# A change to a kernel

A Trainium2 kernel in Tile for eight cores. Each change is traced through the code before it is run; then its result is given, and at the end why.

## The inputs

From the reference program:

~~~python
kernel_name = 'mk_adj_preln_d1_adj_128_a03a24'
_drawn_inputs = setup_float32
def setup_float32(seed: int = 0):
    np.random.seed(seed)
    _w = jnp.asarray
    def _rec_inputs():
        import jax
        import jax.numpy as jnp
        _gk = jax.random.key(0)
        x = -0.000929 + 1 * jax.random.normal(jax.random.fold_in(_gk, 1), (8192, 128), jnp.float32)
        _a = jax.random.bernoulli(jax.random.fold_in(_gk, 2), 0.000976562, (8192, 8192))
        _a = jnp.logical_or(_a, jnp.eye(8192, dtype=bool))
        _af = _a.astype(jnp.float32)
        _af = _af * jax.random.uniform(jax.random.fold_in(_gk, 3), (8192, 8192), jnp.float32, 0.05, 1e+09)
        adj = _af
        return x, adj
    x, adj = _rec_inputs()
    def _L0_gnn_setup():
        import jax, jax.numpy as jnp
        import numpy as np
        N, F_IN, F_OUT, H = (8192, 128, 128, 4)
        NEG = -1000000000.0
        key = jax.random.key(0)
        k1, k2, k3, k4, k5 = jax.random.split(key, 5)
        x = jax.random.normal(k1, (N, F_IN), dtype=jnp.float32)
        edge = jax.random.uniform(k2, (N, N)) < 0.05
        mask = jnp.where(edge, 0.0, NEG).astype(jnp.float32)
        def xavier(k, shape, fan_in, fan_out):
            lim = float(np.sqrt(6.0 / (fan_in + fan_out)))
            return jax.random.uniform(k, shape, minval=-lim, maxval=lim, dtype=jnp.float32)
        W = xavier(k3, (H, F_IN, F_OUT), F_IN, F_OUT)
        a_src = xavier(k4, (H, F_OUT), F_OUT, 1)
        a_tgt = xavier(k5, (H, F_OUT), F_OUT, 1)
        return {'x': x, 'mask': mask, 'W': W, 'a_src': a_src, 'a_tgt': a_tgt}
    _L0_gnn_all = _L0_gnn_setup()
    _L0_gnn_in = {k: v for k, v in _L0_gnn_all.items() if k in ('W', 'a_src', 'a_tgt', )}
    del _L0_gnn_all
    return {
        "x": x,
        "adj": adj,
        "L0_gnn_W": _L0_gnn_in["W"],
        "L0_gnn_a_src": _L0_gnn_in["a_src"],
        "L0_gnn_a_tgt": _L0_gnn_in["a_tgt"],
    }
def setup_float32(seed=0):
    import zlib
    import numpy as np
    out = dict(_drawn_inputs(seed))
    spreads = {}
    factors = {}
    for name, (base, spread) in spreads.items():
        noise = np.random.default_rng([zlib.crc32(name.encode()), seed]).standard_normal(out[name].shape)
        drawn = base * np.exp(spread * noise) if base else spread * noise
        out[name] = jnp.asarray(drawn.astype(out[name].dtype))
    for name, factor in factors.items():
        out[name] = (out[name] * factor).astype(out[name].dtype)
    return out
def setup_inputs():
    return {k: jnp.asarray(v).astype(jnp.bfloat16) for k, v in setup_float32(0).items()}
~~~

## The kernel

This version passes the check below.

~~~python
from contextlib import ExitStack
from concourse import mybir, masks
import concourse.bass as bass
from concourse.kernels.custom_comms.mesh import tile_mesh_allgather_device
dt = mybir.dt
AF = mybir.ActivationFunctionType
ALU = mybir.AluOpType
AX = mybir.AxisListType
GROUPS = [list(range(8))]
NC = 8
RT = 8
H = 4
BW = 112
SW = 64
def input_shard_spec():
    rows = ("core_a", "core_b", "hbm")
    return {"x": (rows, None), "adj": (rows, None)}
SIZES0 = (8,) * 8
SIZES1 = (8,) * 7 + (4, 2, 2)
LAG = 2
def is_v(ps, j, hh):
    return ((2 * j + hh) * 3) % 10 >= 3
def kernel(tc, ins, outs):
    nc = tc.nc
    f32, bf, f16 = dt.float32, dt.bfloat16, dt.float16
    x, adj = ins["x"], ins["adj"]
    Wd, asd, atd = ins["L0_gnn_W"], ins["L0_gnn_a_src"], ins["L0_gnn_a_tgt"]
    out = outs[0]
    with (
        tc.sbuf_pool(name="const", bufs=1) as cp,
        tc.sbuf_pool(name="work", bufs=2) as wp,
        tc.psum_pool(name="xps", bufs=2) as xp,
        tc.psum_pool(name="accps", bufs=1) as accp,
        ExitStack() as stack,
    ):
        prostack = ExitStack()
        pr = prostack.enter_context(tc.sbuf_pool(name="pro", bufs=1))
        xj = pr.tile([128, RT, 128], bf, name="xj")
        xo = cp.tile([128, RT, 128], bf, name="xo")
        wsb = cp.tile([128, H, 128], bf, name="wsb")
        abc = pr.tile([128, 2 * H, 128], bf, name="abc")
        nc.sync.dma_start(out=xj[:], in_=x[:, :].rearrange("(b p) f -> p b f", p=128))
        nc.scalar.dma_start(out=wsb[:], in_=Wd[:, :, :].rearrange("h f o -> f h o"))
        nc.scalar.dma_start(out=abc[:, 0:H, :], in_=asd[:, :].unsqueeze(0).to_broadcast([128, H, 128]))
        nc.scalar.dma_start(out=abc[:, H:2 * H, :], in_=atd[:, :].unsqueeze(0).to_broadcast([128, H, 128]))
        nc.sync.dma_start(out=xo[:], in_=x[:, :].rearrange("(p b) f -> p b f", p=128))
        adjt = [cp.tile([128, 10, 1024], bf, name=f"adj{k}") for k in range(2)]
        def load_adj(g):
            t = adjt[g % 2]
            c = g % NC
            cols = slice(c * 1024, c * 1024 + 1024)
            for hf in range(2):
                r0 = hf * 512
                nc.sync.dma_start(
                    out=t[0:BW, hf * 5:hf * 5 + 4, :],
                    in_=adj[r0:r0 + 448, cols].rearrange("(b p) j -> p b j", p=BW),
                )
                nc.sync.dma_start(out=t[0:SW, hf * 5 + 4, :], in_=adj[r0 + 448:r0 + 512, cols])
            return t
        idf = pr.tile([128, 128], f32, name="idf")
        idb = cp.tile([128, 128], bf, name="idb")
        idh = cp.tile([128, 128], f16, name="idh")
        ones = pr.tile([128, 128], f32, name="ones")
        masks.make_identity(nc, idf[:])
        nc.vector.tensor_copy(out=idb[:], in_=idf[:])
        nc.vector.tensor_copy(out=idh[:], in_=idf[:])
        nc.vector.memset(ones[:], 1.0)
        onesb = pr.tile([1, 1024], bf, name="onesb")
        nc.vector.memset(onesb[:], 1.0)
        for k in range(2):
            nc.scalar.dma_start(out=adjt[k][BW:BW + 1, :, :], in_=onesb[:].unsqueeze(1).to_broadcast([1, 10, 1024]))
            for q in (4, 9):
                nc.scalar.dma_start(out=adjt[k][SW:SW + 1, q, :], in_=onesb[:])
        aug = cp.tile([128, H, 2, 512], bf, name="aug")
        nc.gpsimd.memset(aug[:], 0.0)
        nc.gpsimd.tensor_copy(
            out=aug[0:BW, :, :, 0:448].rearrange("p h s (b k) -> p (h s) b k", b=4),
            in_=idb[0:BW, 0:BW].unsqueeze(1).unsqueeze(1).to_broadcast([BW, 2 * H, 4, BW]),
        )
        nc.gpsimd.tensor_copy(
            out=aug[0:SW, :, :, 448:512].rearrange("p h s k -> p (h s) k"),
            in_=idb[0:SW, 0:SW].unsqueeze(1).to_broadcast([SW, 2 * H, SW]),
        )
        hpay = cp.tile([128, 1024], bf, name="hpay")
        stpay = cp.tile([128, 64], f32, name="stpay")
        pay0 = hpay[:]
        bst = pr.tile([128, RT, 6], f32, name="bst")
        mv = pr.tile([128, RT, 2], f32, name="mv")
        rstd = pr.tile([128, RT], f32, name="rstd")
        hn = pr.tile([128, RT, 128], bf, name="hn")
        for b in range(RT):
            nc.vector.bn_stats(out=bst[:, b, :], in_=xj[:, b, :])
        for b in range(RT):
            nc.vector.bn_aggr(out=mv[:, b, :], in_=bst[:, b, :])
        nc.vector.tensor_scalar(out=rstd[:], in0=mv[:, :, 1], scalar1=1e-5, scalar2=None, op0=ALU.add)
        nc.scalar.activation(rstd[:], rstd[:], AF.Sqrt)
        nc.vector.reciprocal(out=rstd[:], in_=rstd[:])
        warm = pr.tile([128, 1], f32, name="warm")
        nc.scalar.activation(warm[:], rstd[:, 0:1], AF.Exp, scale=0.0)
        for b in range(RT):
            nc.vector.tensor_scalar(out=hn[:, b, :], in0=xj[:, b, :], scalar1=mv[:, b, 0:1], scalar2=rstd[:, b:b + 1], op0=ALU.subtract, op1=ALU.mult)
        nc.vector.tensor_scalar(out=pay0, in0=hn[:].rearrange("p b f -> p (b f)"), scalar1=0.0, scalar2=None, op0=ALU.max)
        prod = pr.tile([128, H, 128], f32, name="prod")
        wst = pr.tile([128, 2 * H], f32, name="wst")
        wstb = pr.tile([128, 2 * H], bf, name="wstb")
        for k in range(2):
            nc.vector.tensor_tensor(out=prod[:], in0=wsb[:], in1=abc[:, k * H:(k + 1) * H, :], op=ALU.mult)
            nc.vector.tensor_reduce(out=wst[:, k * H:(k + 1) * H], in_=prod[:], op=ALU.add, axis=AX.X)
        nc.vector.tensor_copy(out=wstb[:], in_=wst[:])
        wrep = cp.tile([128, H, 128], bf, name="wrep")
        nc.vector.tensor_copy(out=wrep[:], in_=wst[:, 0:H].unsqueeze(2).to_broadcast([128, H, 128]))
        hT = cp.tile([128, 1024], bf, name="hT")
        hTp = xp.tile([128, 1024], bf, name="X")
        for b in range(RT):
            nc.tensor.transpose(hTp[:, b * 128:b * 128 + 128], pay0[:, b * 128:b * 128 + 128], idb[:])
        nc.vector.tensor_copy(out=hT[:], in_=hTp[:])
        stp = xp.tile([128, RT, 2 * H], f32, name="X")
        for b in range(RT):
            nc.tensor.matmul(stp[:, b, :], hT[:, b * 128:b * 128 + 128], wstb[:], start=(b == 0), stop=True, skip_group_check=True)
        nc.vector.tensor_copy(out=stpay[:], in_=stp[:].rearrange("p b k -> p (b k)"))
        all0 = cp.tile([128, NC, 1024], bf, name="all0")
        allst = cp.tile([128, NC, 64], f32, name="allst")
        tile_mesh_allgather_device(tc, allst[:], stpay[:], "R p f -> S p R f", replica_groups=GROUPS, stream="st")
        tile_mesh_allgather_device(tc, all0[:], hpay[:], "R p f -> S p R f", replica_groups=GROUPS, stream="h")
        s08 = cp.tile([128, H, 1024], f16, name="s08")
        smx = cp.tile([128, H], f32, name="smx")
        srow = cp.tile([1, 2, 2, 512], bf, name="srow")
        def score_rows(ps):
            for h in (2 * ps, 2 * ps + 1):
                sp = xp.tile([128, 1024], f32, name="X")
                for hf in range(2):
                    nc.tensor.matmul(sp[:, hf * 512:hf * 512 + 512], wrep[:, h, :], hT[:, hf * 512:hf * 512 + 512])
                nc.scalar.activation(s08[:, h, :], sp[:], AF.Copy, scale=0.8)
                nc.vector.tensor_scalar(out=srow[0:1, h % 2, :, :].rearrange("p s k -> p (s k)"), in0=sp[0:1, :], scalar1=0.2, scalar2=None, op0=ALU.mult)
                nc.vector.tensor_reduce(out=smx[:, h:h + 1], in_=sp[:], op=ALU.max, axis=AX.X)
            hs = slice(2 * ps, 2 * ps + 2)
            nc.scalar.dma_start(out=aug[BW:BW + 1, hs, :, 0:448], in_=srow[:, :, :, 0:448])
            nc.scalar.dma_start(out=aug[SW:SW + 1, hs, :, 448:512], in_=srow[:, :, :, 448:512])
        score_rows(0)
        NJ = NC * RT
        nthr = cp.tile([128, NJ, H], f32, name="nthr")
        base = cp.tile([128, NJ, H], f32, name="base")
        def thresholds(c0, c1, ps):
            n = (c1 - c0) * RT
            js = slice(c0 * RT, c1 * RT)
            hs = slice(2 * ps, 2 * ps + 2)
            tcol = allst[:, c0:c1, :].rearrange("p r (b k) -> p (r b) k", k=2 * H)[:, :, H + 2 * ps:H + 2 * ps + 2]
            zt = wp.tile([128, NJ, 2], f32, name="zt", bufs=1)
            nc.vector.tensor_scalar(out=nthr[:, js, hs], in0=tcol, scalar1=-0.8, scalar2=None, op0=ALU.mult)
            nc.vector.tensor_tensor(out=zt[:, 0:n, :], in0=tcol, in1=smx[:, hs].unsqueeze(1).to_broadcast([128, n, 2]), op=ALU.add)
            nc.vector.scalar_tensor_tensor(out=zt[:, 0:n, :], in0=zt[:, 0:n, :], scalar=0.2, in1=zt[:, 0:n, :], op0=ALU.mult, op1=ALU.max)
            nc.vector.tensor_tensor(out=base[:, js, hs], in0=tcol, in1=zt[:, 0:n, :], op=ALU.subtract)
        thresholds(0, 1, 0)
        prostack.close()
        wtp = stack.enter_context(tc.sbuf_pool(name="wts", bufs=17, reuse_waits="tile"))
        amax = cp.tile([128, NJ], f32, name="amax")
        racc = cp.tile([128, 1024], f32, name="racc")
        def col_max(g, t):
            c = g % NC
            t1 = wp.tile([128, 4, 1024], bf, name="t1", bufs=1)
            nc.vector.tensor_tensor(out=t1[0:BW], in0=t[0:BW, 0:4, :], in1=t[0:BW, 5:9, :], op=ALU.max)
            nc.vector.tensor_tensor(out=t1[0:BW, 0:2, :], in0=t1[0:BW, 0:2, :], in1=t1[0:BW, 2:4, :], op=ALU.max)
            nc.vector.tensor_tensor(out=t1[0:BW, 0, :], in0=t1[0:BW, 0, :], in1=t1[0:BW, 1, :], op=ALU.max)
            for k in (4, 9):
                nc.vector.tensor_tensor(out=t1[0:SW, 0, :], in0=t1[0:SW, 0, :], in1=t[0:SW, k, :], op=ALU.max)
            tp = xp.tile([128, RT, BW], bf, name="X")
            for b in range(RT):
                nc.tensor.transpose(tp[:, b, :], t1[0:BW, 0, b * 128:b * 128 + 128], idb[0:BW, 0:BW])
            js = slice(c * RT, c * RT + RT)
            nc.vector.tensor_reduce(out=amax[:, js], in_=tp[:], op=ALU.max, axis=AX.X)
        def open_group(ps, j0, n):
            js, hs = slice(j0, j0 + n), slice(2 * ps, 2 * ps + 2)
            bias = wp.tile([128, RT, 2], f32, name="bias")
            pay = wp.tile([128, 2, n, 2], f32, name="pay")
            nc.vector.tensor_tensor(out=bias[:, 0:n, :], in0=base[:, js, hs], in1=amax[:, js].unsqueeze(2).to_broadcast([128, n, 2]), op=ALU.subtract)
            nc.vector.tensor_scalar(out=pay[:, 0, 0:n, :], in0=bias[:, 0:n, :], scalar1=-1.0, scalar2=None, op0=ALU.mult)
            return bias, pay
        def tiles(ps, j, t, q, bias, pay):
            jt = j % RT
            w = wtp.tile([128, 2, 1024], bf, name="w")
            for hh in range(2):
                h = 2 * ps + hh
                X = xp.tile([128, 1024], f32, name="X")
                v = is_v(ps, j, hh)
                if not v:
                    y = wp.tile([128, 1024], f16, name="y", bufs=3)
                    nc.gpsimd.tensor_scalar(out=y[:], in0=s08[:, h, :], scalar1=60000.0, scalar2=nthr[:, j, h:h + 1], op0=ALU.min, op1=ALU.max)
                    for hf in range(2):
                        nc.tensor.matmul(X[:, hf * 512:hf * 512 + 512], idh[:], y[:, hf * 512:hf * 512 + 512], start=True, stop=True, skip_group_check=True)
                for hf in range(2):
                    for b in range(5):
                        k, n = (BW + 1, BW) if b < 4 else (SW + 1, SW)
                        o = hf * 512 + b * BW
                        nc.tensor.matmul(
                            X[:, o:o + n], t[0:k, hf * 5 + b, jt * 128:jt * 128 + 128], aug[0:k, h, hf, b * BW:b * BW + n],
                            start=(v and b == 0), stop=True, skip_group_check=True,
                        )
                src = X
                if v:
                    src = wp.tile([128, 1024], f32, name="xv", bufs=2)
                    nc.vector.scalar_tensor_tensor(out=src[:], in0=s08[:, h, :], scalar=nthr[:, j, h:h + 1], in1=X[:], op0=ALU.max, op1=ALU.add)
                nc.scalar.activation(w[:, hh, :], src[:], AF.Exp, bias=bias[:, q, hh:hh + 1], accum_out=pay[:, 1, q, hh:hh + 1])
            return w
        def send(n, pay):
            ev = wp.tile([128, NC, 2, n * 2], f32, name="ev")
            tile_mesh_allgather_device(
                tc, ev[:].rearrange("p r k q -> p r (k q)"), pay[:].rearrange("p k a b -> p (k a b)"),
                "R p f -> S p R f", replica_groups=GROUPS, stream="l",
            )
            return ev
        def receive(j0, n, pay, ev):
            Q = 2 * n
            mx = wp.tile([128, 2 * RT], f32, name="mx")
            d = wp.tile([128, NC + 1, 2 * RT], f32, name="d")
            el = wp.tile([128, NC, 2 * RT], f32, name="el")
            lg = wp.tile([128, 2 * RT], f32, name="lg")
            cc = wp.tile([128, 2 * RT], f32, name="cc")
            hc = wp.tile([128, RT, 2, 128], bf, name="hc")
            nc.vector.tensor_reduce(out=mx[:, 0:Q], in_=ev[:, :, 0, 0:Q].rearrange("p r q -> p q r"), op=ALU.max, axis=AX.X)
            nc.vector.tensor_tensor(out=d[:, 0:NC, 0:Q], in0=ev[:, :, 0, 0:Q], in1=mx[:, 0:Q].unsqueeze(1).to_broadcast([128, NC, Q]), op=ALU.subtract)
            nc.vector.tensor_tensor(out=d[:, NC, 0:Q], in0=pay[:, 0, :, :].rearrange("p a b -> p (a b)")[:, 0:Q], in1=mx[:, 0:Q], op=ALU.subtract)
            nc.scalar.activation(d[:, :, 0:Q], d[:, :, 0:Q], AF.Exp)
            nc.vector.tensor_tensor(out=el[:, :, 0:Q], in0=d[:, 0:NC, 0:Q], in1=ev[:, :, 1, 0:Q], op=ALU.mult)
            nc.vector.tensor_reduce(out=lg[:, 0:Q], in_=el[:, :, 0:Q].rearrange("p r q -> p q r"), op=ALU.add, axis=AX.X)
            nc.vector.reciprocal(out=lg[:, 0:Q], in_=lg[:, 0:Q])
            nc.vector.tensor_tensor(out=cc[:, 0:Q], in0=lg[:, 0:Q], in1=d[:, NC, 0:Q], op=ALU.mult)
            for q in range(n):
                c, jt = divmod(j0 + q, RT)
                for hh in range(2):
                    nc.gpsimd.tensor_scalar(
                        out=hc[:, q, hh, :], in0=all0[:, c, jt * 128:jt * 128 + 128],
                        scalar1=cc[:, 2 * q + hh:2 * q + hh + 1], scalar2=1.0, op0=ALU.mult, op1=ALU.mult,
                    )
            return hc
        acc = {}
        def main(ps, j, hcq, w):
            if ps not in acc:
                acc[ps] = accp.tile([128, 2, 1024], f32, name="acc")
            for hh in range(2):
                for hf in range(2):
                    nc.tensor.matmul(
                        acc[ps][:, hh, hf * 512:hf * 512 + 512], hcq[:, hh, :], w[:, hh, hf * 512:hf * 512 + 512],
                        start=(j == 0), stop=(j == NJ - 1),
                    )
        def finish(ps):
            for hh in range(2):
                h = 2 * ps + hh
                z = wp.tile([128, 1024], bf, name="z", bufs=1)
                nc.vector.tensor_copy(out=z[:], in_=acc[ps][:, hh, :])
                v = xp.tile([128, RT, 128], f32, name="X")
                for b in range(RT):
                    zb = z[:].rearrange("f (p b) -> f b p", b=RT)
                    hb = hT[:].rearrange("f (p b) -> f b p", b=RT)
                    nc.tensor.matmul(v[:, b, :], zb[:, b, :], wsb[:, h, :], start=(b % 4 == 0), stop=True, skip_group_check=True)
                    nc.tensor.matmul(v[:, b, :], hb[:, b, :], idb[:], start=False, stop=True, skip_group_check=True)
                vf = v[:].rearrange("p b o -> p (b o)")
                mn = wp.tile([128, 1024], f32, name="mn", bufs=1)
                nc.vector.tensor_scalar(out=mn[:], in0=vf, scalar1=0.0, scalar2=None, op0=ALU.min)
                nc.scalar.activation(mn[:], mn[:], AF.Exp)
                if h == 0:
                    nc.vector.scalar_tensor_tensor(out=racc[:], in0=vf, scalar=0.0, in1=mn[:], op0=ALU.max, op1=ALU.add)
                else:
                    nc.vector.scalar_tensor_tensor(out=mn[:], in0=vf, scalar=0.0, in1=mn[:], op0=ALU.max, op1=ALU.add)
                    nc.vector.tensor_tensor(out=racc[:], in0=racc[:], in1=mn[:], op=ALU.add)
        groups = []
        for ps in range(2):
            j0 = 0
            for n in (SIZES0 if ps == 0 else SIZES1):
                groups.append((ps, j0, n))
                j0 += n
        at = {0: load_adj(0), 1: load_adj(1)}
        col_max(0, at[0])
        todo = []
        pend = None
        first = True
        for gi, (ps, j0, n) in enumerate(groups):
            bias, pay = open_group(ps, j0, n)
            ws = []
            for q in range(n):
                j = j0 + q
                g = ps * NC + j // RT
                if pend is not None and q == min(LAG, n - 1):
                    pp, pj, pn, ppay, pev, pws = pend
                    hc = receive(pj, pn, ppay, pev)
                    todo += [(pp, pj + k, hc[:, k], pws[k]) for k in range(pn)]
                    pend = None
                rest = n - q
                for _ in range(-(-len(todo) // rest) if q >= min(LAG, n - 1) else 0):
                    main(*todo.pop(0))
                ws.append(tiles(ps, j, at[g], q, bias, pay))
                if j % RT == RT - 1 and g + 2 < 2 * NC:
                    at[g + 2] = load_adj(g + 2)
                if j % RT == 3 and ps == 0 and g + 1 < NC:
                    if first:
                        thresholds(1, NC, 0)
                        score_rows(1)
                        thresholds(0, NC, 1)
                        first = False
                    col_max(g + 1, at[g + 1])
            if ps == 1 and j0 == 0:
                finish(0)
            pend = (ps, j0, n, pay, send(n, pay), ws)
        pp, pj, pn, ppay, pev, pws = pend
        hc = receive(pj, pn, ppay, pev)
        for k in range(pn):
            main(pp, pj + k, hc[:, k], pws[k])
        finish(1)
        stack.close()
        fp = stack.enter_context(tc.sbuf_pool(name="finp", bufs=1, reuse_waits="tile"))
        res = cp.tile([128, 1024], bf, name="res")
        nc.vector.tensor_scalar(out=racc[:], in0=racc[:], scalar1=0.25, scalar2=-1.0, op0=ALU.mult, op1=ALU.add)
        nc.vector.tensor_tensor(out=res[:], in0=racc[:], in1=xo[:].rearrange("p b f -> p (b f)"), op=ALU.add)
        fin = fp.tile([128, NC, 1024], bf, name="fin")
        tile_mesh_allgather_device(tc, fin[:], res[:], "R p f -> S p R f", replica_groups=GROUPS)
        nc.sync.dma_start(out=out[:, :].rearrange("(r p b) f -> p r (b f)", r=NC, p=128), in_=fin[:])
~~~

## The check

Each version is built for the chip and then run in the instruction-level simulator with its race detector on. The run must end, and the outputs must be finite and agree with the reference within bounds. A version can fail by a data race, a semaphore race, a deadlock, NaN or inf, wrong values, a read of memory that it has not written, or a refusal by the build. The simulator fills memory that was never written with NaN and refuses most reads of bytes that still belong to an earlier tile. Tile gives a tile its slot at its first write; tiles of one tag take their slots in the order in which the code first writes them, while other ready work may be reordered; a deadlock over slots is found when the kernel is built.

## Change 1, to the kernel above

~~~diff
--- before.py
+++ after.py
@@ -15,11 +15,11 @@
 def input_shard_spec():
     rows = ("core_a", "core_b", "hbm")
     return {"x": (rows, None), "adj": (rows, None)}
-SIZES0 = (8,) * 8
-SIZES1 = (8,) * 7 + (4, 2, 2)
-LAG = 2
-def is_v(ps, j, hh):
-    return ((2 * j + hh) * 3) % 10 >= 3
+SIZES = ((16,) * 4, (16,) * 4, (16,) * 4, (16, 16, 16, 8, 4, 2, 2))
+LAG = 6
+NMAX = 16
+def is_v(h, j):
+    return (j * 3) % 10 >= 3
 def kernel(tc, ins, outs):
     nc = tc.nc
     f32, bf, f16 = dt.float32, dt.bfloat16, dt.float16
@@ -29,7 +29,7 @@
     with (
         tc.sbuf_pool(name="const", bufs=1) as cp,
         tc.sbuf_pool(name="work", bufs=2) as wp,
-        tc.psum_pool(name="xps", bufs=2) as xp,
+        tc.psum_pool(name="xps", bufs=3) as xp,
         tc.psum_pool(name="accps", bufs=1) as accp,
         ExitStack() as stack,
     ):
@@ -124,35 +124,35 @@
         tile_mesh_allgather_device(tc, all0[:], hpay[:], "R p f -> S p R f", replica_groups=GROUPS, stream="h")
         s08 = cp.tile([128, H, 1024], f16, name="s08")
         smx = cp.tile([128, H], f32, name="smx")
-        srow = cp.tile([1, 2, 2, 512], bf, name="srow")
-        def score_rows(ps):
-            for h in (2 * ps, 2 * ps + 1):
-                sp = xp.tile([128, 1024], f32, name="X")
-                for hf in range(2):
-                    nc.tensor.matmul(sp[:, hf * 512:hf * 512 + 512], wrep[:, h, :], hT[:, hf * 512:hf * 512 + 512])
-                nc.scalar.activation(s08[:, h, :], sp[:], AF.Copy, scale=0.8)
-                nc.vector.tensor_scalar(out=srow[0:1, h % 2, :, :].rearrange("p s k -> p (s k)"), in0=sp[0:1, :], scalar1=0.2, scalar2=None, op0=ALU.mult)
-                nc.vector.tensor_reduce(out=smx[:, h:h + 1], in_=sp[:], op=ALU.max, axis=AX.X)
-            hs = slice(2 * ps, 2 * ps + 2)
-            nc.scalar.dma_start(out=aug[BW:BW + 1, hs, :, 0:448], in_=srow[:, :, :, 0:448])
-            nc.scalar.dma_start(out=aug[SW:SW + 1, hs, :, 448:512], in_=srow[:, :, :, 448:512])
-        score_rows(0)
+        def score_row(h):
+            sp = xp.tile([128, 1024], f32, name="X")
+            for hf in range(2):
+                nc.tensor.matmul(sp[:, hf * 512:hf * 512 + 512], wrep[:, h, :], hT[:, hf * 512:hf * 512 + 512])
+            srow = wp.tile([1, 2, 512], bf, name="srow")
+            nc.vector.tensor_scalar(out=srow[0:1, :, :].rearrange("p s k -> p (s k)"), in0=sp[0:1, :], scalar1=0.2, scalar2=None, op0=ALU.mult)
+            nc.scalar.activation(s08[:, h, :], sp[:], AF.Copy, scale=0.8)
+            nc.vector.tensor_reduce(out=smx[:, h:h + 1], in_=sp[:], op=ALU.max, axis=AX.X)
+            nc.sync.dma_start(out=aug[BW:BW + 1, h, :, 0:448], in_=srow[:, :, 0:448])
+            nc.sync.dma_start(out=aug[SW:SW + 1, h, :, 448:512], in_=srow[:, :, 448:512])
+        score_row(0)
         NJ = NC * RT
-        nthr = cp.tile([128, NJ, H], f32, name="nthr")
-        base = cp.tile([128, NJ, H], f32, name="base")
-        def thresholds(c0, c1, ps):
+        nthr = cp.tile([128, H, NJ], f32, name="nthr")
+        base = cp.tile([128, H, NJ], f32, name="base")
+        def thresholds(c0, c1, h):
             n = (c1 - c0) * RT
             js = slice(c0 * RT, c1 * RT)
-            hs = slice(2 * ps, 2 * ps + 2)
-            tcol = allst[:, c0:c1, :].rearrange("p r (b k) -> p (r b) k", k=2 * H)[:, :, H + 2 * ps:H + 2 * ps + 2]
-            zt = wp.tile([128, NJ, 2], f32, name="zt", bufs=1)
-            nc.vector.tensor_scalar(out=nthr[:, js, hs], in0=tcol, scalar1=-0.8, scalar2=None, op0=ALU.mult)
-            nc.vector.tensor_tensor(out=zt[:, 0:n, :], in0=tcol, in1=smx[:, hs].unsqueeze(1).to_broadcast([128, n, 2]), op=ALU.add)
-            nc.vector.scalar_tensor_tensor(out=zt[:, 0:n, :], in0=zt[:, 0:n, :], scalar=0.2, in1=zt[:, 0:n, :], op0=ALU.mult, op1=ALU.max)
-            nc.vector.tensor_tensor(out=base[:, js, hs], in0=tcol, in1=zt[:, 0:n, :], op=ALU.subtract)
+            tcol = allst[:, c0:c1, :].rearrange("p r (b k) -> p r b k", k=2 * H)[:, :, :, H + h]
+            zt = wp.tile([128, NC, RT], f32, name="zt", bufs=1)
+            z = zt[:, c0:c1, :]
+            nv = nthr[:, h, js].rearrange("p (r b) -> p r b", b=RT)
+            bv = base[:, h, js].rearrange("p (r b) -> p r b", b=RT)
+            nc.vector.tensor_scalar(out=nv, in0=tcol, scalar1=-0.8, scalar2=None, op0=ALU.mult)
+            nc.vector.tensor_scalar(out=z, in0=tcol, scalar1=smx[:, h:h + 1], scalar2=None, op0=ALU.add)
+            nc.vector.scalar_tensor_tensor(out=z, in0=z, scalar=0.2, in1=z, op0=ALU.mult, op1=ALU.max)
+            nc.vector.tensor_tensor(out=bv, in0=tcol, in1=z, op=ALU.subtract)
         thresholds(0, 1, 0)
         prostack.close()
-        wtp = stack.enter_context(tc.sbuf_pool(name="wts", bufs=17, reuse_waits="tile"))
+        wtp = stack.enter_context(tc.sbuf_pool(name="wts", bufs=34, reuse_waits="tile"))
         amax = cp.tile([128, NJ], f32, name="amax")
         racc = cp.tile([128, 1024], f32, name="racc")
         def col_max(g, t):
@@ -168,143 +168,147 @@
                 nc.tensor.transpose(tp[:, b, :], t1[0:BW, 0, b * 128:b * 128 + 128], idb[0:BW, 0:BW])
             js = slice(c * RT, c * RT + RT)
             nc.vector.tensor_reduce(out=amax[:, js], in_=tp[:], op=ALU.max, axis=AX.X)
-        def open_group(ps, j0, n):
-            js, hs = slice(j0, j0 + n), slice(2 * ps, 2 * ps + 2)
-            bias = wp.tile([128, RT, 2], f32, name="bias")
-            pay = wp.tile([128, 2, n, 2], f32, name="pay")
-            nc.vector.tensor_tensor(out=bias[:, 0:n, :], in0=base[:, js, hs], in1=amax[:, js].unsqueeze(2).to_broadcast([128, n, 2]), op=ALU.subtract)
-            nc.vector.tensor_scalar(out=pay[:, 0, 0:n, :], in0=bias[:, 0:n, :], scalar1=-1.0, scalar2=None, op0=ALU.mult)
+        def open_group(h, j0, n):
+            js = slice(j0, j0 + n)
+            bias = wp.tile([128, NMAX], f32, name="bias")
+            pay = wp.tile([128, 2, n], f32, name="pay")
+            nc.vector.tensor_tensor(out=bias[:, 0:n], in0=base[:, h, js], in1=amax[:, js], op=ALU.subtract)
+            nc.vector.tensor_tensor(out=pay[:, 0, :], in0=amax[:, js], in1=base[:, h, js], op=ALU.subtract)
             return bias, pay
-        def tiles(ps, j, t, q, bias, pay):
+        def tile_y(h, j):
+            y = wp.tile([128, 1024], f16, name="y", bufs=3)
+            nc.vector.tensor_scalar(out=y[:], in0=s08[:, h, :], scalar1=nthr[:, h, j:j + 1], scalar2=None, op0=ALU.max)
+            return y
+        def tile_w(h, j, t, q, bias, pay, y):
             jt = j % RT
-            w = wtp.tile([128, 2, 1024], bf, name="w")
-            for hh in range(2):
-                h = 2 * ps + hh
-                X = xp.tile([128, 1024], f32, name="X")
-                v = is_v(ps, j, hh)
-                if not v:
-                    y = wp.tile([128, 1024], f16, name="y", bufs=3)
-                    nc.gpsimd.tensor_scalar(out=y[:], in0=s08[:, h, :], scalar1=60000.0, scalar2=nthr[:, j, h:h + 1], op0=ALU.min, op1=ALU.max)
-                    for hf in range(2):
-                        nc.tensor.matmul(X[:, hf * 512:hf * 512 + 512], idh[:], y[:, hf * 512:hf * 512 + 512], start=True, stop=True, skip_group_check=True)
+            w = wtp.tile([128, 1024], bf, name="w")
+            X = xp.tile([128, 1024], f32, name="X")
+            if y is not None:
                 for hf in range(2):
-                    for b in range(5):
-                        k, n = (BW + 1, BW) if b < 4 else (SW + 1, SW)
-                        o = hf * 512 + b * BW
-                        nc.tensor.matmul(
-                            X[:, o:o + n], t[0:k, hf * 5 + b, jt * 128:jt * 128 + 128], aug[0:k, h, hf, b * BW:b * BW + n],
-                            start=(v and b == 0), stop=True, skip_group_check=True,
-                        )
-                src = X
-                if v:
-                    src = wp.tile([128, 1024], f32, name="xv", bufs=2)
-                    nc.vector.scalar_tensor_tensor(out=src[:], in0=s08[:, h, :], scalar=nthr[:, j, h:h + 1], in1=X[:], op0=ALU.max, op1=ALU.add)
-                nc.scalar.activation(w[:, hh, :], src[:], AF.Exp, bias=bias[:, q, hh:hh + 1], accum_out=pay[:, 1, q, hh:hh + 1])
+                    nc.tensor.matmul(X[:, hf * 512:hf * 512 + 512], idh[:], y[:, hf * 512:hf * 512 + 512], start=True, stop=True, skip_group_check=True)
+            for hf in range(2):
+                for b in range(5):
+                    k, n = (BW + 1, BW) if b < 4 else (SW + 1, SW)
+                    o = hf * 512 + b * BW
+                    nc.tensor.matmul(
+                        X[:, o:o + n], t[0:k, hf * 5 + b, jt * 128:jt * 128 + 128], aug[0:k, h, hf, b * BW:b * BW + n],
+                        start=(y is None and b == 0), stop=True, skip_group_check=True,
+                    )
+            src = X
+            if y is None:
+                src = wp.tile([128, 1024], f32, name="xv", bufs=2)
+                nc.vector.scalar_tensor_tensor(out=src[:], in0=s08[:, h, :], scalar=nthr[:, h, j:j + 1], in1=X[:], op0=ALU.max, op1=ALU.add)
+            nc.scalar.activation(w[:], src[:], AF.Exp, bias=bias[:, q:q + 1], accum_out=pay[:, 1, q:q + 1])
             return w
         def send(n, pay):
-            ev = wp.tile([128, NC, 2, n * 2], f32, name="ev")
+            ev = wp.tile([128, NC, 2, n], f32, name="ev")
             tile_mesh_allgather_device(
-                tc, ev[:].rearrange("p r k q -> p r (k q)"), pay[:].rearrange("p k a b -> p (k a b)"),
+                tc, ev[:].rearrange("p r k q -> p r (k q)"), pay[:].rearrange("p k a -> p (k a)"),
                 "R p f -> S p R f", replica_groups=GROUPS, stream="l",
             )
             return ev
         def receive(j0, n, pay, ev):
-            Q = 2 * n
-            mx = wp.tile([128, 2 * RT], f32, name="mx")
-            d = wp.tile([128, NC + 1, 2 * RT], f32, name="d")
-            el = wp.tile([128, NC, 2 * RT], f32, name="el")
-            lg = wp.tile([128, 2 * RT], f32, name="lg")
-            cc = wp.tile([128, 2 * RT], f32, name="cc")
-            hc = wp.tile([128, RT, 2, 128], bf, name="hc")
-            nc.vector.tensor_reduce(out=mx[:, 0:Q], in_=ev[:, :, 0, 0:Q].rearrange("p r q -> p q r"), op=ALU.max, axis=AX.X)
-            nc.vector.tensor_tensor(out=d[:, 0:NC, 0:Q], in0=ev[:, :, 0, 0:Q], in1=mx[:, 0:Q].unsqueeze(1).to_broadcast([128, NC, Q]), op=ALU.subtract)
-            nc.vector.tensor_tensor(out=d[:, NC, 0:Q], in0=pay[:, 0, :, :].rearrange("p a b -> p (a b)")[:, 0:Q], in1=mx[:, 0:Q], op=ALU.subtract)
-            nc.scalar.activation(d[:, :, 0:Q], d[:, :, 0:Q], AF.Exp)
-            nc.vector.tensor_tensor(out=el[:, :, 0:Q], in0=d[:, 0:NC, 0:Q], in1=ev[:, :, 1, 0:Q], op=ALU.mult)
-            nc.vector.tensor_reduce(out=lg[:, 0:Q], in_=el[:, :, 0:Q].rearrange("p r q -> p q r"), op=ALU.add, axis=AX.X)
-            nc.vector.reciprocal(out=lg[:, 0:Q], in_=lg[:, 0:Q])
-            nc.vector.tensor_tensor(out=cc[:, 0:Q], in0=lg[:, 0:Q], in1=d[:, NC, 0:Q], op=ALU.mult)
+            mx = wp.tile([128, NMAX], f32, name="mx")
+            d = wp.tile([128, NC + 1, NMAX], f32, name="d")
+            el = wp.tile([128, NC, NMAX], f32, name="el")
+            lg = wp.tile([128, NMAX], f32, name="lg")
+            cc = wp.tile([128, NMAX], f32, name="cc")
+            hc = wp.tile([128, NMAX, 128], bf, name="hc")
+            nc.vector.tensor_reduce(out=mx[:, 0:n], in_=ev[:, :, 0, :].rearrange("p r q -> p q r"), op=ALU.max, axis=AX.X)
+            nc.vector.tensor_tensor(out=d[:, 0:NC, 0:n], in0=ev[:, :, 0, :], in1=mx[:, 0:n].unsqueeze(1).to_broadcast([128, NC, n]), op=ALU.subtract)
+            nc.vector.tensor_tensor(out=d[:, NC, 0:n], in0=pay[:, 0, :], in1=mx[:, 0:n], op=ALU.subtract)
+            nc.scalar.activation(d[:, :, 0:n], d[:, :, 0:n], AF.Exp)
+            nc.vector.tensor_tensor(out=el[:, :, 0:n], in0=d[:, 0:NC, 0:n], in1=ev[:, :, 1, :], op=ALU.mult)
+            nc.vector.tensor_reduce(out=lg[:, 0:n], in_=el[:, :, 0:n].rearrange("p r q -> p q r"), op=ALU.add, axis=AX.X)
+            nc.vector.reciprocal(out=lg[:, 0:n], in_=lg[:, 0:n])
+            nc.vector.tensor_tensor(out=cc[:, 0:n], in0=lg[:, 0:n], in1=d[:, NC, 0:n], op=ALU.mult)
             for q in range(n):
                 c, jt = divmod(j0 + q, RT)
-                for hh in range(2):
-                    nc.gpsimd.tensor_scalar(
-                        out=hc[:, q, hh, :], in0=all0[:, c, jt * 128:jt * 128 + 128],
-                        scalar1=cc[:, 2 * q + hh:2 * q + hh + 1], scalar2=1.0, op0=ALU.mult, op1=ALU.mult,
-                    )
+                eng = nc.gpsimd if n > 4 else nc.vector
+                eng.tensor_scalar(
+                    out=hc[:, q, :], in0=all0[:, c, jt * 128:jt * 128 + 128],
+                    scalar1=cc[:, q:q + 1], scalar2=1.0, op0=ALU.mult, op1=ALU.mult,
+                )
             return hc
         acc = {}
-        def main(ps, j, hcq, w):
-            if ps not in acc:
-                acc[ps] = accp.tile([128, 2, 1024], f32, name="acc")
-            for hh in range(2):
-                for hf in range(2):
-                    nc.tensor.matmul(
-                        acc[ps][:, hh, hf * 512:hf * 512 + 512], hcq[:, hh, :], w[:, hh, hf * 512:hf * 512 + 512],
-                        start=(j == 0), stop=(j == NJ - 1),
-                    )
-        def finish(ps):
-            for hh in range(2):
-                h = 2 * ps + hh
-                z = wp.tile([128, 1024], bf, name="z", bufs=1)
-                nc.vector.tensor_copy(out=z[:], in_=acc[ps][:, hh, :])
-                v = xp.tile([128, RT, 128], f32, name="X")
-                for b in range(RT):
-                    zb = z[:].rearrange("f (p b) -> f b p", b=RT)
-                    hb = hT[:].rearrange("f (p b) -> f b p", b=RT)
-                    nc.tensor.matmul(v[:, b, :], zb[:, b, :], wsb[:, h, :], start=(b % 4 == 0), stop=True, skip_group_check=True)
-                    nc.tensor.matmul(v[:, b, :], hb[:, b, :], idb[:], start=False, stop=True, skip_group_check=True)
-                vf = v[:].rearrange("p b o -> p (b o)")
-                mn = wp.tile([128, 1024], f32, name="mn", bufs=1)
-                nc.vector.tensor_scalar(out=mn[:], in0=vf, scalar1=0.0, scalar2=None, op0=ALU.min)
-                nc.scalar.activation(mn[:], mn[:], AF.Exp)
-                if h == 0:
-                    nc.vector.scalar_tensor_tensor(out=racc[:], in0=vf, scalar=0.0, in1=mn[:], op0=ALU.max, op1=ALU.add)
-                else:
-                    nc.vector.scalar_tensor_tensor(out=mn[:], in0=vf, scalar=0.0, in1=mn[:], op0=ALU.max, op1=ALU.add)
-                    nc.vector.tensor_tensor(out=racc[:], in0=racc[:], in1=mn[:], op=ALU.add)
+        def main(h, j, hcq, w):
+            if h not in acc:
+                acc[h] = accp.tile([128, 1024], f32, name="acc")
+            for hf in range(2):
+                nc.tensor.matmul(
+                    acc[h][:, hf * 512:hf * 512 + 512], hcq, w[:, hf * 512:hf * 512 + 512],
+                    start=(j == 0), stop=(j == NJ - 1),
+                )
+        def finish(h):
+            z = wp.tile([128, 1024], bf, name="z", bufs=1)
+            nc.vector.tensor_copy(out=z[:], in_=acc[h][:])
+            v = xp.tile([128, RT, 128], f32, name="X")
+            for b in range(RT):
+                zb = z[:].rearrange("f (p b) -> f b p", b=RT)
+                hb = hT[:].rearrange("f (p b) -> f b p", b=RT)
+                nc.tensor.matmul(v[:, b, :], zb[:, b, :], wsb[:, h, :], start=(b % 4 == 0), stop=True, skip_group_check=True)
+                nc.tensor.matmul(v[:, b, :], hb[:, b, :], idb[:], start=False, stop=True, skip_group_check=True)
+            vf = v[:].rearrange("p b o -> p (b o)")
+            mn = wp.tile([128, 1024], f32, name="mn", bufs=1)
+            nc.vector.tensor_scalar(out=mn[:], in0=vf, scalar1=0.0, scalar2=None, op0=ALU.min)
+            nc.scalar.activation(mn[:], mn[:], AF.Exp)
+            if h == 0:
+                nc.vector.scalar_tensor_tensor(out=racc[:], in0=vf, scalar=0.0, in1=mn[:], op0=ALU.max, op1=ALU.add)
+            else:
+                nc.vector.scalar_tensor_tensor(out=mn[:], in0=vf, scalar=0.0, in1=mn[:], op0=ALU.max, op1=ALU.add)
+                nc.vector.tensor_tensor(out=racc[:], in0=racc[:], in1=mn[:], op=ALU.add)
         groups = []
-        for ps in range(2):
+        for h in range(H):
             j0 = 0
-            for n in (SIZES0 if ps == 0 else SIZES1):
-                groups.append((ps, j0, n))
+            for n in SIZES[h]:
+                groups.append((h, j0, n))
                 j0 += n
+        order = [(h, j) for h in range(H) for j in range(NJ)]
         at = {0: load_adj(0), 1: load_adj(1)}
         col_max(0, at[0])
         todo = []
         pend = None
-        first = True
-        for gi, (ps, j0, n) in enumerate(groups):
-            bias, pay = open_group(ps, j0, n)
+        ys = {}
+        def want_y(k):
+            if k < len(order) and not is_v(*order[k]):
+                ys[k] = tile_y(*order[k])
+        for k in range(2):
+            want_y(k)
+        k = 0
+        for gi, (h, j0, n) in enumerate(groups):
+            bias, pay = open_group(h, j0, n)
             ws = []
             for q in range(n):
                 j = j0 + q
-                g = ps * NC + j // RT
-                if pend is not None and q == min(LAG, n - 1):
-                    pp, pj, pn, ppay, pev, pws = pend
+                g = h * NC + j // RT
+                lag = min(LAG, n - 1)
+                if pend is not None and q == lag:
+                    ph, pj, pn, ppay, pev, pws = pend
                     hc = receive(pj, pn, ppay, pev)
-                    todo += [(pp, pj + k, hc[:, k], pws[k]) for k in range(pn)]
+                    todo += [(ph, pj + i, hc[:, i, :], pws[i]) for i in range(pn)]
                     pend = None
-                rest = n - q
-                for _ in range(-(-len(todo) // rest) if q >= min(LAG, n - 1) else 0):
+                want_y(k + 2)
+                ws.append(tile_w(h, j, at[g], q, bias, pay, ys.pop(k, None)))
+                for _ in range(-(-len(todo) // (n - q)) if q >= lag else 0):
                     main(*todo.pop(0))
-                ws.append(tiles(ps, j, at[g], q, bias, pay))
-                if j % RT == RT - 1 and g + 2 < 2 * NC:
+                if j % RT == RT - 1 and g + 2 < H * NC:
                     at[g + 2] = load_adj(g + 2)
-                if j % RT == 3 and ps == 0 and g + 1 < NC:
-                    if first:
+                if j % RT == 3 and h == 0 and g + 1 < NC:
+                    if g == 0:
                         thresholds(1, NC, 0)
-                        score_rows(1)
-                        thresholds(0, NC, 1)
-                        first = False
                     col_max(g + 1, at[g + 1])
-            if ps == 1 and j0 == 0:
-                finish(0)
-            pend = (ps, j0, n, pay, send(n, pay), ws)
-        pp, pj, pn, ppay, pev, pws = pend
+                if h + 1 < H and j == 40:
+                    score_row(h + 1)
+                    thresholds(0, NC, h + 1)
+                k += 1
+            if h > 0 and j0 == 0:
+                finish(h - 1)
+            pend = (h, j0, n, pay, send(n, pay), ws)
+        ph, pj, pn, ppay, pev, pws = pend
         hc = receive(pj, pn, ppay, pev)
-        for k in range(pn):
-            main(pp, pj + k, hc[:, k], pws[k])
-        finish(1)
+        for i in range(pn):
+            main(ph, pj + i, hc[:, i, :], pws[i])
+        finish(H - 1)
         stack.close()
         fp = stack.enter_context(tc.sbuf_pool(name="finp", bufs=1, reuse_waits="tile"))
         res = cp.tile([128, 1024], bf, name="res")
~~~

### Trace

1. The diff, in order.
   - `SIZES`, `LAG`, `NMAX`, `is_v`: one head per pass instead of a pair, groups of 16 row-blocks instead of 8, lag 6.
   - `xps` goes from 2 to 3 buffers of tag "X".
   - `score_row(h)`: `srow` moves to the work pool, and the `aug` row DMAs move to sync.
   - `nthr` and `base` become `[128, H, NJ]`; `thresholds(c0, c1, h)` writes one head.
   - `wts` has 34 buffers of `[128, 1024]` bf16.
   - `open_group`, `tile_y`, `tile_w`, `send`, `receive`, `main`, `finish` lose the `hh` dimension; y is made on VectorE, ahead of its matmul.
   - Driver: `want_y` two tiles ahead, mains after `tile_w`, `score_row(h + 1)` at `j == 40`, `finish(h - 1)` after each first group.

2. PSUM. An "X" tile is 1024 fp32 = 4096 B, two 2 KiB banks; three make 6 banks. "acc" is `[128, 1024]` fp32, 2 banks. The total is 8 of the 8 banks the Trainium skill's PSUM page gives per partition. The other X tiles (`hTp` and `tp` bf16, `stp`, `sp`, `v`) are no larger. It fits exactly.

3. SBUF. `wts` was 17 × 4096 B = 69632 B and is now 34 × 2048 B = 69632 B. `srow` was 4096 B in const and is 2 × 2048 B in work. `hc` stays 4096 B per slot (16·128·2). `ev` is 8·2·16·4 = 1024 B, as for 8·2·16 before. No growth worth adding up.

4. Does the w pool stall? At a group's q = 6 the pending 16 w tiles and 7 current ones are live, 23 in all. From q = 6 the mains run ceil(16/10) = 2 a trip, and at q = n − 1 the divisor is 1, so the list empties. The peak is at most 32 of 34 slots. In the tail (8, 4, 2, 2) `lag` is 6, 3, 1, 1, and each receives and drains. No cycle over w.

5. Does y run out of its 3 slots? `is_v` is false for j mod 10 in {0, 4, 7}. For k = 0, `want_y(0)` writes one, j = 1 and j = 2 make none. The window k..k+2 holds at most one non-v index inside a pass (gaps 4, 3, 3). Across a pass, j = 60 then the next pass's j = 0 is a gap of 4. At most one live y, so three slots suffice.

6. Is y's data ready? `want_y(0)` reads `nthr[:, 0, 0:1]`, written by `thresholds(0, 1, 0)`. j = 10 is asked for at k = 8, after `thresholds(1, NC, 0)`, emitted at the end of trip j = 3. For the next head, index 0 is asked for at j = 62; `score_row(h + 1)` and `thresholds(0, NC, h + 1)` came at j = 40. Every `nthr` read has its write.

7. acc with one buffer. In group (h, 0) the pending mains belong to h − 1 and drain by q = 15; `finish(h - 1)` then reads `acc[h - 1]`; `main(h, 0, ...)` is first called in the next group. The slot passes on in that order.

8. The remaining readers of per-head data are in `open_group`. For the first group `groups[0]` is (0, 0, 16), so `js = slice(0, 16)`. It is called before any trip of the q loop:
   `nc.vector.tensor_tensor(out=bias[:, 0:n], in0=base[:, h, js], in1=amax[:, js], op=ALU.subtract)`.
   Who has written `base[:, 0, 0:16]` by then? `thresholds(0, 1, 0)` has n = 8 and js = 0:8, so `bv` covers columns 0 to 7 only. Columns 8 to 15 come from `thresholds(1, NC, 0)`, which sits under `if j % RT == 3 and h == 0 and g + 1 < NC` and `if g == 0`: inside the loop, after `tile_w` of j = 3. That is later in program order.

9. Is `amax` better placed? Before the loop only `col_max(0, at[0])` runs; it writes `js = slice(0, 8)`. `amax[:, 8:16]` comes from `col_max(1, at[1])`, also in trip j = 3. Both inputs are therefore unwritten in columns 8 to 15 when `open_group` reads them.

10. Could scheduling rescue the read? The reads are traced first and the writes second, so the tracked relation is write-after-read: the later writes must wait for this read. Moving them ahead would break that dependency. Before this diff the groups held 8, so `open_group(0, 0, 8)` asked for exactly columns 0:8 and the (0, 8, 8) group opened after trip j = 3; the group size of 16 is what breaks the match.

11. Does something else fill those bytes? `base` and `amax` are const-pool tiles with bufs=1 and names of their own, and no memset touches them. The bytes hold the simulator's NaN fill. `bias[:, 8:16]` and `pay[:, 0, 8:16]` are to be computed from them.

12. The next group repeats it: (0, 16, 16) opens after trip j = 15. `col_max(2)` ran at j = 11 and wrote 16:24; `col_max(3)` waits for j = 19. So `amax[:, 24:32]` is unwritten, though `base` is complete by then. Passes h ≥ 1 find all of `amax` written.

13. Remaining places. `srow` with shape `[1, 2, 512]` matches `aug[BW:BW + 1, h, :, 0:448]` as `[1, 2, 448]`. `hc[:, i, :]` is 128 columns of bf16 for the stationary operand. GpSimd's `tensor_scalar` in `receive` touches only SBUF tiles. `load_adj(g + 2)` at the last trip of block g follows that block's readers, and `col_max(g + 1)` finds its block loaded. Nothing here comes earlier than step 8.

14. Weighing. The fault of steps 8 and 9 is certain on every schedule and comes with the first group, before any exchange of `pay`. No space, slot or bank problem was found ahead of it at build. The cause and first event is a read of `base` and `amax` columns never written. The forecast is a failure by reading unwritten memory.

Verdict before the run: it reads memory that it has not written, or goes out of bounds (chance of passing: 3 in 100).

### Result

The version read memory that it had not written, or went out of bounds.

~~~text
concourse.bass_interp.WorkerFailure: Worker process crashed during simulation: 1 (exit code 1), 2 (exit code 1), 3 (exit code 1), 4 (exit code 1), 5 (exit code 1), 6 (exit code 1), 8 (exit code 1)
Worker 1 raised RuntimeError: Attempt to read data for sbuf tensor base_238 (id: 36) accessed memory that's partially uninitialized
(The other workers' errors are in this exception's `raised`, and on stderr.)
~~~

## Trying a fix

Step 8 names the read: `base_238`, read on worker 1, is `base`, whose columns 8:16 lack a write when `open_group(0, 0, 16)` runs. Steps 9 and 12 give the same slip for `amax`. Each block of 8 columns must be read only when its row-blocks begin.

~~~diff
--- before.py
+++ after.py
@@ -169,11 +169,12 @@
             js = slice(c * RT, c * RT + RT)
             nc.vector.tensor_reduce(out=amax[:, js], in_=tp[:], op=ALU.max, axis=AX.X)
-        def open_group(h, j0, n):
-            js = slice(j0, j0 + n)
+        def open_group(n):
             bias = wp.tile([128, NMAX], f32, name="bias")
             pay = wp.tile([128, 2, n], f32, name="pay")
-            nc.vector.tensor_tensor(out=bias[:, 0:n], in0=base[:, h, js], in1=amax[:, js], op=ALU.subtract)
-            nc.vector.tensor_tensor(out=pay[:, 0, :], in0=amax[:, js], in1=base[:, h, js], op=ALU.subtract)
             return bias, pay
+        def fill_group(h, j, q, m, bias, pay):
+            js = slice(j, j + m)
+            nc.vector.tensor_tensor(out=bias[:, q:q + m], in0=base[:, h, js], in1=amax[:, js], op=ALU.subtract)
+            nc.vector.tensor_tensor(out=pay[:, 0, q:q + m], in0=amax[:, js], in1=base[:, h, js], op=ALU.subtract)
         def tile_y(h, j):
             y = wp.tile([128, 1024], f16, name="y", bufs=3)
@@ -277,9 +278,11 @@
         k = 0
         for gi, (h, j0, n) in enumerate(groups):
-            bias, pay = open_group(h, j0, n)
+            bias, pay = open_group(n)
             ws = []
             for q in range(n):
                 j = j0 + q
                 g = h * NC + j // RT
+                if q == 0 or j % RT == 0:
+                    fill_group(h, j, q, min(n - q, RT - j % RT), bias, pay)
                 lag = min(LAG, n - 1)
                 if pend is not None and q == lag:
~~~

Columns 8:16 are now read at j = 8, after `thresholds(1, NC, 0)` and `col_max(1)` of trip j = 3; columns 24:32 at j = 24, after `col_max(3)` of j = 19. Groups of 16 fill twice, the tail of 8, 4, 2, 2 once each, so `bias` and `pay` are complete before `send`. No space is added. The exchange, the three X slots and the single `acc` slot have not yet run to the end and may hide another fault; their order reads sound. Chance of passing: 85 in 100.

The patched version passed the check.

The pass confirms that filling `bias` and `pay` block by block closes both the `base` and the `amax` gaps in the simulator; the patched version was not run on a chip. It cures the fault and keeps the groups of 16 in all heads. The text before the run says each block "must be read only when its row-blocks begin", which is stricter than needed: for columns 8:16 any point after the calls that end trip j = 3 and before the `tile_w` of j = 8, which reads `bias[:, 8:9]`, would do. No other place needs mending.

## Why change 1 failed

The rule is that a VectorE read of a tile needs an earlier write, in program order, of every byte that it takes. It comes from the check's account of unwritten memory and from the code; Tile orders accesses as they are traced and supplies no missing write. The passing kernel was protected by groups of 8 in its first pass, each opened after its own block had been produced. A chip would be harmed: `bias` and `pay` would take whatever SBUF held (not run).

The trace in hindsight. Step 8 decided it, by asking who had written columns 8 to 15 of `base` before the first `open_group`.

Step 4 is false in "From q = 6 the mains run ceil(16/10) = 2 a trip": with 16 pending it is 2 a trip for q = 6 to 11 and 1 a trip for q = 12 to 15, 16 in all; its bound of 32 slots still holds.

The faults of steps 9 and 12, `amax[:, 8:16]` and `amax[:, 24:32]`, are absent from the patched version: it reads these columns at j = 8 and j = 24, and `col_max(1)` and `col_max(3)` ran at j = 3 and j = 19. Its pass also closes, in the check, the doubts on PSUM, the w and y slots and the single `acc` buffer, with groups of 16 in head 0.

To carry over. When a change widens the groups that slice per-block tables, compare each group's column range at its opening with what the staggered producers (here `thresholds`, whose call in trip j = 3 writes all the later blocks of head 0, and `col_max`, run one block ahead in the first pass) have written by that point in program order.
